# A change to a kernel

A Trainium2 kernel in raw Bass. Each change is traced through the code before it is run; then its result is given, and at the end why.

## The inputs

The reference program's inputs, by name, type and shape:

~~~text
L0_attn_x: float32 [16, 512, 128]
L0_attn_Wq: float32 [128, 128]
L0_attn_Wk: float32 [128, 128]
L0_attn_Wv: float32 [128, 128]
L0_attn_Wproj: float32 [128, 128]
L0_attn_lambda_q1: float32 [4]
L0_attn_lambda_k1: float32 [4]
L0_attn_lambda_q2: float32 [4]
L0_attn_lambda_k2: float32 [4]
L0_ffn_ln1_w: float32 [128]
L0_ffn_ln2_w: float32 [128]
L0_ffn_Wq: float32 [128, 128]
L0_ffn_Wk: float32 [128, 32]
L0_ffn_Wv: float32 [128, 32]
L0_ffn_Wo: float32 [128, 128]
L0_ffn_Wr: float32 [128, 8]
L0_ffn_Wg: float32 [8, 128, 256]
L0_ffn_Wu: float32 [8, 128, 256]
L0_ffn_Wd: float32 [8, 256, 128]
L1_attn_Wq: float32 [8, 128, 128]
L1_attn_bq: float32 [8, 128]
L1_attn_Wk: float32 [8, 128, 128]
L1_attn_bk: float32 [8, 128]
L1_attn_Wv: float32 [8, 128, 128]
L1_attn_bv: float32 [8, 128]
L1_attn_Wo: float32 [8, 128, 128]
L1_attn_bo: float32 [8, 128]
L1_attn_ln1_s: float32 [8, 128]
L1_attn_ln1_b: float32 [8, 128]
L1_attn_W1: float32 [8, 128, 512]
L1_attn_b1: float32 [8, 512]
L1_attn_W2: float32 [8, 512, 128]
L1_attn_b2: float32 [8, 128]
L1_attn_ln2_s: float32 [8, 128]
L1_attn_ln2_b: float32 [8, 128]
L1_ffn_fast_b: float32 [16, 16]
L1_ffn_w_fc: float32 [512, 128]
L1_ffn_w_proj: float32 [128, 512]
L1_ffn_u: float32 [512, 16]
L1_ffn_v: float32 [16, 128]
L1_ffn_gate: float32 []
~~~

## The kernel

This version passes the check below. Parts that the changes do not touch are left out, as marked.

~~~python
from contextlib import ExitStack
import concourse.bass as bass
from concourse import mybir
F32 = mybir.dt.float32
BF16 = mybir.dt.bfloat16
ALU = mybir.AluOpType
ACT = mybir.ActivationFunctionType
AX = mybir.AxisListType
P = 128
SEQ = 512
NT = SEQ // P
HD = 8
# ... lines 13 to 30 left out
def tile_of(T, b, t):
    return T[:, ds(NT * b + t, 1), :].rearrange("p a d -> p (a d)")
def grouped_attention(nc, C, XT, H, R, NB):
# ... lines 34 to 44 left out
    with ExitStack() as ctx:
        def sb(name, shape, dt=F32):
            return ctx.enter_context(nc.sbuf_tensor("ga_" + name, shape, dt))
# ... lines 48 to 96 left out
        one = sb("one", [P, 2, NT, E])
# ... lines 98 to 111 left out
        S = ctx.enter_context(nc.psum_tensor("ga_S", [P, 6, 512], F32))
        O = ctx.enter_context(nc.psum_tensor("ga_O", [P, 512], F32))
        M = ctx.enter_context(nc.psum_tensor("ga_M", [P, 512], F32))
# ... lines 115 to 187 left out
        def pe_program(pe):
# ... lines 189 to 221 left out
            def project_v(c):
                bank_free()
                for t in range(NT):
                    last = pe.matmul(M[:, t * 32:(t + 1) * 32], xnT[:, t * P:(t + 1) * P], wv[:, :],
                                     start=(t == 0), stop=(t == NT - 1), skip_group_check=True)
                last.then_inc(v_filled, 1)
                taken[0] = (v_taken, c + 1)
            def turn_max(c):
                bank_free()
                pe.wait_ge(shift_ready, c + 1)
                for t in range(NT):
                    last = pe.transpose(Mb[0:48, t * P:(t + 1) * P],
                                        mp[:, t, :, :, :].rearrange("p i j h -> p (i j h)"),
                                        C["identb"][:, :])
                last.then_inc(m_turned, 1)
                taken[0] = (mT_copied, c + 1)
            def turn_o(b, g):
                bank_free()
                pe.wait_ge(o_copied, 4 * b + g + 1)
                for t in range(NT):
                    last = pe.transpose(M[:, t * P:(t + 1) * P], oT[:, t * P:(t + 1) * P],
                                        C["ident"][:, :])
                last.then_inc(o_turned, 1)
                taken[0] = (o_used, 4 * b + g + 1)
            def turn_y(p):
                bank_free()
                pe.wait_ge(y_ready, p + 1)
                for t in range(NT):
                    last = pe.transpose(M[:, t * P:(t + 1) * P], y[:, t, :],
                                        C["ident"][:, :])
                last.then_inc(yT_filled, 1)
                taken[0] = (yT_copied, p + 1)
            def project_out(p):
                bank_free()
                for t in range(NT):
                    last = pe.matmul(M[:, t * P:(t + 1) * P], yT[:, t * P:(t + 1) * P], wout[:, :],
                                     start=(t == 0), stop=(t == NT - 1), skip_group_check=True)
                last.then_inc(proj_filled, 1)
                taken[0] = (sum_done, p + 1)
            def turn_h(r):
                bank_free()
                pe.wait_ge(row_ready, r + 1)
                for t in range(NT):
                    last = pe.transpose(M[:, t * P:(t + 1) * P], rows[:, r % 2, t, 0:P],
                                        C["ident"][:, :])
                last.then_inc(h_turned, 1)
                taken[0] = (h_copied, r + 1)
            def route(r):
                bank_free()
                for t in range(NT):
                    last = pe.matmul(M[:, t * E:(t + 1) * E], hT[:, t * P:(t + 1) * P], wr[:, :],
                                     start=(t == 0), stop=(t == NT - 1), skip_group_check=True)
                last.then_inc(logits_filled, 1)
                taken[0] = (logits_taken, r + 1)
            def rank(r):
                bank_free()
                pe.wait_ge(sel_ready, r + 1)
                pe.matmul(M[:, 0:NT * E], matsb[:, 0, :], sel[:, :, :], start=True, stop=False,
                          skip_group_check=True)
                for t in range(1, NT):
                    pe.matmul(M[:, t * E:NT * E], matsb[:, 1, :], sel[:, 0:NT - t, :], start=False,
                              stop=False, skip_group_check=True)
                for t in range(NT):
                    last = pe.matmul(M[:, NT * E:NT * E + E], matsb[:, 1, :], sel[:, t, :],
                                     start=False, stop=(t == NT - 1), skip_group_check=True)
                last.then_inc(ranks_filled, 1)
                taken[0] = (ranks_taken, r + 1)
            def operands(n, i, height):
# ... lines 290 to 295 stand in the diff
                    pe.wait_ge(m_loaded, 32 * (n // 8 + 1))
                max_before = u + 3 * AHEAD - 2
                if max_before <= LAST_MAX:
                    pe.wait_ge(max_taken, max_before + 1)
                else:
# ... lines 301 to 309 stand in the diff
                        bank = banks[:, i, :]
                        if part == 0:
                            o, cols, q0 = j * P, P, j * P
                        else:
                            o, cols = LATER[j]
                            o, q0 = o - 512 * part, SEQ - cols
                        last = pe.matmul(bank[:, o:o + cols], k[:, j * P:(j + 1) * P],
                                         q[:, q0:q0 + cols], start=(part > 0),
                                         stop=(part > 0 or j == 3), skip_group_check=True)
                last.then_inc(scored, 1)
            def max_scores(n, part):
                u = 3 * n + part
                if n % 8 == 0 and part == 0:
                    pe.wait_ge(q_loaded, 32 * (n // 8 + 1))
                    pe.wait_ge(k_loaded, 32 * (n // 8 + 1))
                score_before = u - 3 * AHEAD - 1
                if score_before >= 0:
                    pe.wait_ge(probs, score_before + 1)
                elif u >= 3:
# ... lines 329 to 337 stand in the diff
                        q, k = operands(n, i, KR)
                        k0, cols = (a * P, P) if part == 0 else (0, a * P)
                        last = pe.matmul(banks[:, i, o:o + cols], q[:, a * P:(a + 1) * P],
                                         k[:, k0:k0 + cols], start=(part > 0),
                                         stop=(part > 0 or a == 3), skip_group_check=True)
                last.then_inc(max_filled, 1)
            def weigh(n, rounds):
                for r in rounds:
                    j, off = r // 2, r % 2
                    for c in range(4):
                        o, cols = LATER[j] if off else (j * P, P)
                        q0 = SEQ - cols if off else j * P
                        last = pe.matmul(O[32 * c:32 * c + 32, q0:q0 + cols],
                                         V[:, (n // 4) % BUF, j, n % 4, :],
                                         PT[:, (2 * n + c // 2) % RING, c % 2, o:o + cols],
                                         start=(r == 1), stop=(r == 6), skip_group_check=True)
                return last
            pe.wait_ge(w_scaled, 1)
            pe.wait_ge(zeroed, 1)
            pe.wait_ge(ones_loaded, 32)
            for b in range(-3, NB + 2):
                p, c, c2, c3, r = b - 1, b + 1, b + 2, b + 3, b - 2
                for s in range(8):
                    n = 8 * b + s + 1
                    m = 8 * b + s + 1 + AHEAD
                    group = 4 * b + s // 2 - 1
                    attending, scanning = 0 <= n < 8 * NB, 0 <= m < 8 * NB and b > -2
                    weighing = 0 <= group < 4 * NB
                    if attending:
                        score(n, 0)
                    if s == 0 and exists(p):
                        turn_o(p, 2)
                    if s == 1 and exists(r):
                        turn_h(r)
                    if s == 2 and exists(p):
                        turn_o(p, 3)
                    if s == 3 and exists(r):
                        rank(r)
                    if s == 4 and exists(b):
                        turn_o(b, 0)
                    if s == 5 and exists(c):
                        turn_max(c)
                    if s == 6 and exists(b):
                        turn_o(b, 1)
                    if s == 7 and exists(c3):
                        project_qs(c3)
                    if scanning:
                        max_scores(m, 0)
                    if weighing and s % 2 == 0:
                        pe.wait_ge(probs, 6 * group + 6)
                        if group:
                            pe.wait_ge(o_copied, group)
                        weigh(group, EARLY[0])
                    if weighing and s % 2 == 1:
                        weigh(group, DIAG[0])
                    if attending:
                        score(n, 1)
                    if scanning:
# ... lines 396 to 414 left out
                    if scanning:
# ... lines 416 to 517 left out
        def pool_program(pool):
            def scales(c):
# ... lines 520 to 524 left out
                pool.tensor_tensor(rstd[:, 0, :], rstd[:, 0, :], C["half"][:, 0:NT], ALU.pow)
# ... lines 526 to 532 left out
                pool.tensor_tensor(rstd[:, 1, :], rstd[:, 1, :], C["half"][:, 0:NT], ALU.pow)
# ... lines 534 to 564 left out
            def make_rows(p):
# ... lines 566 to 568 left out
                pool.tensor_tensor(ss[:, :], ss[:, :], C["half"][:, 0:NT], ALU.pow)
# ... lines 570 to 574 left out
                pool.tensor_tensor(rows[:, p % 2, :, 0:P], H[:, 4 * p:4 * p + 4, :],
                                   ss[:, :].unsqueeze(2).to_broadcast([P, NT, P]), ALU.mult
# ... lines 577 to 613 left out
            for half in range(2):
                pool.wait_ge(scattered[half], 16 * 2 * NT * (NB // 2))
        def dve_program(v):
# ... lines 617 to 663 left out
            def take_max(n, part):
                u = 3 * n + part
                v.wait_ge(max_filled, u + 1)
                h = 2 * (n % 8)
                if part == 2:
                    v.tensor_reduce(bm[:, h:h + 2, 8], max_banks(u)[:, :, 0:256], AX.X, ALU.max
                                    ).then_inc(max_taken, 1)
                else:
                    v.tensor_reduce(bm[:, h:h + 2, 4 * part:4 * part + 4],
                                    max_banks(u).rearrange("p i (a n) -> p i a n", n=P), AX.X,
                                    ALU.max).then_inc(max_taken, 1)
# ... lines 675 to 699 left out
            def combine(b, g):
# ... lines 701 to 707 left out
                shares = rsum[:, :].rearrange("p (t c) -> p t c", t=NT).unsqueeze(3)
                last = v.tensor_tensor(lanes, o[:, :, 0:VD].rearrange("p (t c) d -> p t c d", t=NT),
                                       shares.to_broadcast([P, NT, 4, VD]), ALU.mult)
# ... lines 711 to 720 left out
            def choose(r):
# ... lines 722 to 735 left out
                v.tensor_tensor(one[:, :, :, :].rearrange("p j t e -> p (j t) e"),
                                C["iota8"][:, :].unsqueeze(1).to_broadcast([P, 2 * NT, E]),
                                topf[:, :, :].rearrange("p j t -> p (j t)").unsqueeze(2
                                ).to_broadcast([P, 2 * NT, E]), ALU.is_equal)
# ... lines 740 to 742 left out
            def place(r):
                v.wait_ge(ranks_filled, r + 1)
                v.tensor_tensor(pos[:, :, :], M[:, 0:NT * E].rearrange("p (t e) -> p t e", t=NT),
                                run[:, :].unsqueeze(1).to_broadcast([P, NT, E]), ALU.add)
# ... lines 747 to 757 left out
            def make_plan():
# ... lines 759 to 764 left out
                v.tensor_tensor(over[:, 0:16, :].rearrange("p k e -> p e k"),
                                n.unsqueeze(2).to_broadcast([P, E, 16]),
                                steps.unsqueeze(1).to_broadcast([P, E, 16]), ALU.is_gt)
                v.drain()
                v.tensor_reduce(tiles, over[:, 0:16, :].rearrange("p k e -> p e k"), AX.X, ALU.add)
                v.drain()
                v.tensor_tensor(over[:, 0:E, :], tiles.unsqueeze(1).to_broadcast([P, E, E]),
                                upto.rearrange("p (a e) -> p a e", a=E), ALU.mult)
                v.drain()
                v.tensor_reduce(below, over[:, 0:E, :], AX.X, ALU.add)
                v.drain()
                v.tensor_tensor(over[:, :, :], below.unsqueeze(1).to_broadcast([P, TILES, E]),
                                tile_no.unsqueeze(2).to_broadcast([P, TILES, E]), ALU.is_le)
                v.drain()
                v.tensor_reduce(plan[:, 1, :], over[:, :, :], AX.X, ALU.add)
                v.drain()
                v.tensor_tensor(over[:, :, :], over[:, :, :],
                                tiles.unsqueeze(1).to_broadcast([P, TILES, E]), ALU.mult)
                v.drain()
                v.tensor_reduce(plan[:, 0, :], over[:, :, :], AX.X, ALU.add)
                v.drain()
                v.tensor_tensor(plan[:, 0, :], tile_no, plan[:, 0, :], ALU.subtract)
                v.drain()
                v.tensor_scalar(plan[:, 0, :], plan[:, 0, :], float(SEQ), None, ALU.mult)
                v.drain()
                v.scalar_tensor_tensor(out=plan[:, 0, :], in0=plan[:, 1, :], scalar=float(REGION),
                                       in1=plan[:, 0, :], op0=ALU.mult, op1=ALU.add)
                v.drain()
                v.tensor_scalar(plan[:, 1, :], plan[:, 1, :], float(E - 1), None, ALU.min)
                v.drain()
                v.tensor_copy(R["plan"][:, :, :], plan[:, :, :]).then_inc(plan_ready, 1)
            def make_shares():
                e, w = R["share"][:, 0, :], R["share"][:, 1, :]
                v.wait_ge(gap_exp, 1)
                v.tensor_scalar(w, e, 1.0, None, ALU.add)
                v.drain()
                v.reciprocal(w, w)
                v.drain()
                v.tensor_tensor(e, e, w, ALU.mult)
                v.drain()
            measure(0)
            v.memset(mT[0:3, :], 1.0).then_inc(ones_made, 1)
            v.memset(V[:, :, :, :, :], 0.0)
            v.drain()
            v.memset(blank[:, 0:P], 0.0)
            v.memset(blank[:, P:ROW], 2.0 * NTOK)
            v.memset(V[:, :, :, :, VD:VD + 1], 1.0).then_inc(zeroed, 1)
            v.wait_ge(lead_loaded, 16 * 4)
            v.tensor_scalar(wq[:, :, :], wq[:, :, :], lnw[:, 0:1], None, ALU.mult)
            v.tensor_scalar(wk[:, :], wk[:, :], lnw[:, 0:1], None, ALU.mult)
            v.tensor_scalar(wv[:, :], wv[:, :], lnw[:, 0:1], None, ALU.mult).then_inc(w_scaled, 1)
            centre(0)
            v.wait_ge(w_loaded, 16 * 8)
            v.tensor_copy(run[:, :], first_row)
            v.tensor_copy(token[:, :], vecs[:, 88 + TILES:92 + TILES])
            v.tensor_scalar(wr[:, :], wr[:, :], ln2w[:, 0:1], None, ALU.mult)
            for b in range(-3, NB + 2):
                p, c, c2, c3, r = b - 1, b + 1, b + 2, b + 3, b - 2
# ... lines 823 to 830 stand in the diff
                        combine(p, 3)
                    if s == 3 and exists(r):
                        place(r)
                    if s == 4 and exists(b):
                        combine(b, 0)
                    if s == 6 and exists(b):
# ... lines 837 to 842 stand in the diff
                        split_q(c2)
                    if s == 0 and c2 == 0:
                        centre(1)
                    if s == 4 and exists(p):
                        add_out(p)
                    if s == 6 and exists(c3):
                        cosines(c3)
                    if s == 6 and c3 == 0:
                        measure(1)
                    if s == 7 and exists(c3):
                        rotate_k(c3)
                    if scanning:
                        take_max(m, 2)
                    if s == 0 and exists(c2):
                        split_k(c2)
                    if s == 0 and c2 == 0:
                        v.tensor_copy(matsb[:, :, :], mats[:, :, :])
                    if s == 1 and exists(r):
                        choose(r)
                    if s == 2 and 2 <= c3 < NB:
                        measure(c3)
                    if s == 3 and exists(c):
                        shift(c)
                if b == -2:
                    for m in range(AHEAD - 7):
                        for part in range(3):
                            take_max(m, part)
            make_plan()
            make_shares()
        def sp_program(sp):
            def store_q(c):
                sp.wait_ge(q_split, c + 1)
                if c >= 2:
                    sp.wait_ge(q_loaded, 32 * (c - 1))
                sp.dma_start(stq[c % 2, :, 0:3, :], partsQ[:, 0:1, :].to_broadcast([P, 3, SEQ])
                             ).then_inc(q_stored, 16)
                sp.dma_start(stq[c % 2, :, 3:5, :], partsQ[:, 1:2, :].to_broadcast([P, 2, SEQ])
                             ).then_inc(q_stored, 16)
                sp.dma_start(stq[c % 2, :, 5:6, :], partsQ[:, 2:3, :]).then_inc(q_stored, 16)
            def store_k(c):
                sp.wait_ge(k_split, c + 1)
                if c >= 2:
                    sp.wait_ge(k_loaded, 32 * (c - 1))
                sp.dma_start(stk[c % 2, :, 0:3, :], partsK[:, 0:3, :]).then_inc(k_stored, 16)
                sp.dma_start(stk[c % 2, :, 3:5, :], partsK[:, 0:2, :]).then_inc(k_stored, 16)
                sp.dma_start(stk[c % 2, :, 5:6, :], partsK[:, 0:1, :]).then_inc(k_stored, 16)
            def load_q(c):
                sp.wait_ge(q_stored, 48 * (c + 1))
                if c >= BUF:
                    sp.wait_ge(scored, 24 * (c - BUF + 1))
                for e in range(2):
                    sp.dma_start(qT[64 * e:64 * e + KR, c % BUF, :, :],
                                 stq[c % 2].rearrange("(p e d) s n -> e (d s) p n", e=2, d=HD)[e]
                                 ).then_inc(q_loaded, 16)
            def load_k(c):
                sp.wait_ge(k_stored, 48 * (c + 1))
                for e in range(2):
                    sp.dma_start(kT[64 * e:64 * e + KR, c % BUF, :, :],
# ... lines 901 to 926 left out
            for e in range(2):
                sp.dma_start(kT[64 * e + KR:64 * e + KR + 3, :, :, :].rearrange("p c g n -> p (c g) n"),
                             mT[0:3, :].unsqueeze(1).to_broadcast([3, BUF * KV, SEQ])
                             ).then_inc(ones_loaded, 16)
            sp.wait_ge(zeroed, 1)
            for k in range(SPARE):
                sp.dma_start(rows_of(xs, E * REGION + SEQ * k),
                             blank[:, :].unsqueeze(1).to_broadcast([P, NT, ROW])).then_inc(padded, 16)
# ... lines 935 to 945 left out
            for e in range(E):
                row = sp.value_load(R["pads"][0:1, e:e + 1], min_val=0, max_val=E * REGION)
                sp.dma_start(rows_of(xs, row), blank[:, :].unsqueeze(1).to_broadcast([P, NT, ROW])
                             ).then_inc(padded, 16)
            sp.wait_ge(padded, 16 * (SPARE + E))
        with nc.Block() as block:
            block.sync(sp_program)
            block.tensor(pe_program)
            block.scalar(act_program)
            block.gpsimd(pool_program)
            block.vector(dve_program)
    nc.clear_and_free_semaphores(own)
    nc.all_engine_barrier()
def diff_attention(nc, C, XT, NB):
# ... lines 960 to 964 left out
    def later(i):
# ... lines 966 to 968 left out
    with ExitStack() as ctx:
        def sb(name, shape, dt=F32):
            return ctx.enter_context(nc.sbuf_tensor("da_" + name, shape, dt))
# ... lines 972 to 1001 left out
        SX = ctx.enter_context(nc.psum_tensor("da_SX", [P, 2, 512], F32))
        SY = ctx.enter_context(nc.psum_tensor("da_SY", [P, 3, 512], F32))
        O = ctx.enter_context(nc.psum_tensor("da_O", [P, 512], F32))
        M = ctx.enter_context(nc.psum_tensor("da_M", [P, 2, 512], F32))
# ... lines 1006 to 1048 left out
        def pe_program(pe):
# ... lines 1050 to 1089 left out
            def project_v(c):
# ... lines 1091 to 1094 left out
                for t in range(NT):
                    last = pe.matmul(M[:, 0, t * P:(t + 1) * P], xnT[:, t * P:(t + 1) * P], w[:, 4, :],
                                     start=(t == 0), stop=(t == NT - 1), skip_group_check=True)
# ... lines 1098 to 1135 left out
            def project_out(p):
                pe.wait_ge(yT_copied, p + 1)
                for t in range(NT):
                    last = pe.matmul(M[:, 1, t * P:(t + 1) * P], yT[:, t * P:(t + 1) * P], wout[:, :],
                                     start=(t == 0), stop=(t == NT - 1), skip_group_check=True)
# ... lines 1141 to 1144 left out
            def score_diagonal(n):
# ... lines 1146 to 1151 left out
                for j in range(NT):
                    t = slice(j * P, (j + 1) * P)
                    pe.matmul(SX[:, 0, t], ka[:, t], qa[:, t], start=True, stop=True,
                              skip_group_check=True)
                    last = pe.matmul(SX[:, 1, t], kb[:, t], qb[:, t], start=True, stop=True,
                                     skip_group_check=True)
                last.then_inc(x_ready, 1)
            def score_later(n):
# ... lines 1160 to 1162 left out
                pe.matmul(SY[:, 1, 0:256], ka[:, P:2 * P], qa[:, 2 * P:SEQ], start=True, stop=True,
                          skip_group_check=True).then_inc(shared_half, 1)
                pe.matmul(SY[:, 2, 0:384], kb[:, 0:P], qb[:, P:SEQ], start=True, stop=True,
                          skip_group_check=True)
                pe.matmul(SY[:, 0, 0:384], ka[:, 0:P], qa[:, P:SEQ], start=True, stop=True,
                          skip_group_check=True)
                pe.matmul(SY[:, 2, 384:512], kb[:, 2 * P:3 * P], qb[:, 3 * P:SEQ], start=True,
                          stop=True, skip_group_check=True)
                pe.matmul(SY[:, 0, 384:512], ka[:, 2 * P:3 * P], qa[:, 3 * P:SEQ], start=True,
                          stop=True, skip_group_check=True)
                pe.wait_ge(shared_half, n + 1)
                pe.matmul(SY[:, 1, 256:512], kb[:, P:2 * P], qb[:, 2 * P:SEQ], start=True, stop=True,
                          skip_group_check=True).then_inc(y_scored, 1)
            def weigh(n, rounds):
                for r in rounds:
                    j, off = r // 2, r % 2
                    for c in range(4):
                        if off:
                            o, cols = later(c % 2)[j]
# ... lines 1182 to 1184 left out
                        last = pe.matmul(O[32 * c:32 * c + 32, q0:q0 + cols],
                                         V[:, (n // 4) % 2, j, 2 * (n % 4) + c % 2, :],
                                         PT[:, (2 * n + c // 2) % RING, c % 2, o:o + cols],
                                         start=(r == 1), stop=(r == 6), skip_group_check=True)
# ... lines 1189 to 1335 left out
        def pool_program(pool):
            def rsqrt_stats(c):
# ... lines 1338 to 1340 left out
                pool.tensor_tensor(rstd[:, :], rstd[:, :], C["half"][:, 0:NT], ALU.pow
# ... lines 1342 to 1350 left out
            def mask(n):
                pool.wait_ge(probs_x, n + 1)
                d = PT[:, n % RING, :, 0:512].rearrange("p i (j q) -> p i j q", j=NT)
                pool.affine_select(d, d, [[0, 2], [0, NT], [1, P]], ALU.is_ge, 0.0, base=0,
                                   channel_multiplier=-1).then_inc(masked, 1)
# ... lines 1356 to 1361 left out
            mask(0)
            for b in range(NB):
                c, c2 = b + 1, b + 2
                for m in range(8):
                    n = 8 * b + m + 1
                    if n < 8 * NB:
                        mask(n)
# ... lines 1369 to 1377 left out
        def dve_program(v):
# ... lines 1379 to 1424 left out
            def combine(b, g):
# ... lines 1426 to 1431 left out
                v.tensor_tensor(u[:, :, :, :].rearrange("p t c d -> p (t c) d"),
                                o.rearrange("p (a d) -> p a d", d=32)[:, :, 0:VD],
                                rsum[:, :, :].rearrange("p t c -> p (t c)").unsqueeze(2).to_broadcast(
# ... lines 1435 to 1511 left out
        def sp_program(sp):
# ... lines 1513 to 1515 left out
            def store_q(c):
# ... lines 1517 to 1519 left out
                sp.dma_start(stq[c % 2, :, 0:3, :], parts[:, Q, 0:1, :].to_broadcast([P, 3, SEQ])
                             ).then_inc(stored[Q], 16)
                sp.dma_start(stq[c % 2, :, 3:5, :], parts[:, Q, 1:2, :].to_broadcast([P, 2, SEQ])
# ... lines 1523 to 1531 left out
            def load(c, x, dram, T, half):
                if half == 0:
# ... lines 1534 to 1536 left out
                for e in range(2):
                    sp.dma_start(
                        T[64 * e:64 * e + KR, c % 2, 4 * half:4 * half + 4, :],
                        dram[c % 2].rearrange("(p e d) s n -> e (d s) p n", e=2, d=HD)[e][
                            :, 4 * half:4 * half + 4, :]
                    ).then_inc(loaded[x][half], 16)
# ... lines 1543 to 1547 left out
            for i in range(4):
                sp.dma_start(lam[:, i, :], C["lam_dram"][i].unsqueeze(0).to_broadcast([P, 4])
# ... lines 1550 to 1560 left out
        with nc.Block() as block:
            block.sync(sp_program)
            block.tensor(pe_program)
            block.scalar(act_program)
            block.gpsimd(pool_program)
            block.vector(dve_program)
# ... lines 1567 to 1578 left out
def expert_tiles(nc, C, R):
# ... lines 1580 to 1584 left out
    with ExitStack() as ctx:
        def sb(name, shape, dt=F32):
            return ctx.enter_context(nc.sbuf_tensor("moe_" + name, shape, dt))
        def ps(name, shape, dt=F32):
            return ctx.enter_context(nc.psum_tensor("moe_" + name, shape, dt))
# ... lines 1590 to 1601 left out
        D = ps("D", [P, 2, 512])
# ... lines 1603 to 1615 left out
        def pe_program(pe):
# ... lines 1617 to 1633 left out
            def down(j):
# ... lines 1635 to 1637 left out
                for t in range(NT):
                    for f in range(FC):
                        last = pe.matmul(D[:, j % 2, t * P:(t + 1) * P],
# ... lines 1641 to 1643 left out
                                         skip_group_check=True)
# ... lines 1645 to 1726 left out
        with nc.Block() as block:
            block.sync(sp_program)
            block.tensor(pe_program)
            block.scalar(act_program)
            block.gpsimd(pool_program)
            block.vector(dve_program)
    nc.clear_and_free_semaphores(own)
    nc.all_engine_barrier()
def collect(nc, C, XT, H, XC, R, NB):
    GR = 4
    own = []
    with ExitStack() as ctx:
        def sb(name, shape, dt=F32):
            return ctx.enter_context(nc.sbuf_tensor("tc_" + name, shape, dt))
# ... lines 1741 to 1750 left out
        M = ctx.enter_context(nc.psum_tensor("tc_M", [P, 2, 512], F32))
# ... lines 1752 to 1796 left out
        def pool_program(pool):
            def scale_first(b):
                pool.wait_ge(loaded[b % GR], 32 * (b // GR + 1))
                pool.tensor_tensor(g[:, b % GR, 0, :, :], g[:, b % GR, 0, :, :],
                                   R["share"][:, 1, NT * b:NT * b + NT].unsqueeze(2
                                   ).to_broadcast([P, NT, P]), ALU.mult).then_inc(first_scaled, 1)
            def scales(b):
# ... lines 1804 to 1808 left out
                pool.tensor_tensor(rstd[:, b % 2, :], rstd[:, b % 2, :], C["half"][:, 0:NT], ALU.pow)
# ... lines 1810 to 1855 left out
        with nc.Block() as block:
            block.sync(sp_program)
            block.tensor(pe_program)
            block.scalar(act_program)
            block.gpsimd(pool_program)
            block.vector(dve_program)
    nc.clear_and_free_semaphores(own)
    nc.all_engine_barrier()
def ternary_weights(nc, C, ctx):
    def sb(name, shape):
        return ctx.enter_context(nc.sbuf_tensor("ff_" + name, shape, F32))
    W = {"wfc": sb("wfc", [P, 4, P]), "wpr": sb("wpr", [P, 512]), "uT": sb("uT", [16, 512]),
# ... lines 1868 to 1871 left out
    return W, C["sems"].enter_context(nc.semaphore("ff_w_loaded"))
def load_ternary_weights(sp, C, W, w_loaded):
# ... lines 1874 to 1878 left out
    sp.dma_start(W["gate"][:, :], C["gate_dram"].to_broadcast([P, 1])).then_inc(w_loaded, 16)
def ternary_stage(nc, C, XT, XC, W, NB):
# ... lines 1881 to 1884 left out
    with ExitStack() as ctx:
        def sb(name, shape, dt=F32):
            return ctx.enter_context(nc.sbuf_tensor("ff_" + name, shape, dt))
        def ps(name, shape, dt=F32):
            return ctx.enter_context(nc.psum_tensor("ff_" + name, shape, dt))
        def sem(name):
            return C["sems"].enter_context(nc.semaphore("ff_" + name))
# ... lines 1892 to 1918 left out
        def pe_program(pe):
# ... lines 1920 to 1941 left out
            def down(b):
# ... lines 1943 to 1946 left out
                for t in range(NT):
                    for k in range(KC):
                        last = pe.matmul(Y[:, b % 2, t * P:(t + 1) * P],
                                         r2[:, b % 2, k, t * P:(t + 1) * P], wprT[:, k, :],
                                         start=(t == 0 and k == 0), stop=(k == KC - 1),
                                         skip_group_check=True)
# ... lines 1953 to 1983 left out
        def pool_program(pool):
            def rsqrt_stats(c):
# ... lines 1986 to 1989 left out
                pool.tensor_tensor(rstd[:, c % 2, :], rstd[:, c % 2, :], C["half"][:, 0:NT],
# ... lines 1991 to 2053 left out
        with nc.Block() as block:
            @block.sync
# ... lines 2056 to 2062 left out
            block.tensor(pe_program)
            block.scalar(act_program)
            block.gpsimd(pool_program)
            block.vector(dve_program)
BQ, BK, BV, BO, S1, B1, FB2, S2, B2, FB1, BQ1, BK1 = 0, 1, 2, 3, 4, 5, 6, 7, 8, 9, 13, 14
NPRM = 15
def linear_blocks(nc, C, XC, NBLK, NB):
# ... lines 2070 to 2073 left out
    with ExitStack() as ctx:
        def sb(name, shape, dt=F32):
            return ctx.enter_context(nc.sbuf_tensor("lb_" + name, shape, dt))
        def ps(name, shape, dt=F32):
            return ctx.enter_context(nc.psum_tensor("lb_" + name, shape, dt))
        def sem(name):
            return C["sems"].enter_context(nc.semaphore("lb_" + name))
# ... lines 2081 to 2187 left out
        def pe_program(pe):
# ... lines 2189 to 2280 left out
            def ternary(k):
# ... lines 2282 to 2286 left out
                if k == 1:
                    pe.wait_ge(fv_copied, 1)
                    pe.wait_ge(fk_ready, NG)
                    for t in range(KC):
                        last = pe.matmul(K[:, t * P:(t + 1) * P], W["uT"][:, t * P:(t + 1) * P],
                                         W["fv"][:, :], start=(t == 0), stop=(t == KC - 1),
                                         skip_group_check=True)
# ... lines 2294 to 2381 left out
        def pool_program(pool):
            def rsqrt_stats(i, ready, mv, out, done):
                pool.wait_ge(ready, i + 1)
                pool.tensor_tensor(out[:, :], mv[:, :, 1], eps[:, 0:1].to_broadcast([P, NT]), ALU.add)
                pool.drain()
                pool.tensor_tensor(out[:, :], out[:, :], C["half"][:, 0:NT], ALU.pow
# ... lines 2388 to 2426 left out
        def dve_program(v):
# ... lines 2428 to 2501 left out
            def ternary(k):
# ... lines 2503 to 2515 left out
                if k == 1:
                    v.tensor_tensor(ti, w, rcp[:, 0:KC].unsqueeze(2).to_broadcast([P, KC, P]),
# ... lines 2518 to 2525 left out
                if k == 2:
# ... lines 2527 to 2530 left out
                    v.drain()
                    v.tensor_tensor(w, ti, scl[:, 0:KC].unsqueeze(2).to_broadcast([P, KC, P]),
                                    ALU.mult)
                    v.drain()
                    v.wait_ge(low_filled, 1)
                    v.scalar_tensor_tensor(out=w.rearrange("p k n -> p (k n)"), in0=K[:, :],
                                           scalar=W["gate"][:, 0:1],
                                           in1=w.rearrange("p k n -> p (k n)"), op0=ALU.mult,
                                           op1=ALU.add).then_inc(wfc_ready, 1)
            steps(v, part, ternary)
        with nc.Block() as block:
            @block.sync
            def _(sp):
                sp.dma_start(prm[:, 0:BQ1, 0:NBLK], C["prm_dram"]).then_inc(prm_loaded, 16)
                def load(k, used):
                    if used:
                        sp.wait_ge(v_filled, NB * k)
                    sp.dma_start(wqkv[:, :, :], C["bqkv_dram"][k].rearrange(
                        "p (c n) -> p c n", c=3)).then_inc(wqkv_loaded, 16)
                    if used:
                        sp.wait_ge(o_filled, NB * k)
                    sp.dma_start(wo[:, :], C["bwo_dram"][k]).then_inc(wo_loaded, 16)
                    if used:
                        sp.wait_ge(h_filled, KC * NB * k)
                    sp.dma_start(w1[:, :, :], C["bw1_dram"][k].rearrange(
                        "p (c n) -> p c n", c=KC)).then_inc(w1_loaded, 16)
                    if used:
                        sp.wait_ge(ff_filled, KC * NB * k)
                    sp.dma_start(w2[:, :, :], C["bw2_dram"][k].rearrange(
                        "(c p) n -> p c n", p=P)).then_inc(w2_loaded, 16)
                load(0, False)
                load_ternary_weights(sp, C, C["ff_weights"], C["ff_loaded"])
                for k in range(1, NBLK):
                    load(k, True)
            block.tensor(pe_program)
            block.scalar(act_program)
            block.gpsimd(pool_program)
            block.vector(dve_program)
def layer_stack_kernel(nc, C):
    NB, NBLK = C["x_dram"].shape[0], C["bqkv_dram"].shape[0]
    NTILES = NB * NT
    with ExitStack() as sems, ExitStack() as ctx:
        def sb(name, shape, dt=F32):
            return ctx.enter_context(nc.sbuf_tensor(name, shape, dt))
        C = dict(C, sems=sems)
        XT = sb("XT", [P, NTILES, P])
        ident = sb("ident", [P, P])
        identb = sb("identb", [P, P], BF16)
        half = sb("half", [P, NT])
        rms_eps = sb("rms_eps", [P, 1])
        ln_eps = sb("ln_eps", [P, NT])
        iota8 = sb("iota8", [P, 8])
        R = {"slot": sb("slot", [P, 2, 2, NT], mybir.dt.uint32),
             "share": sb("share", [P, 2, NTILES]),
             "plan": sb("plan", [P, 2, TILES], mybir.dt.int32),
             "pads": sb("pads", [P, E], mybir.dt.int32),
             "xs": nc.dram_tensor("moe_xs", (E * REGION + SPARE * SEQ, ROW), F32, kind="Internal").ap(),
             "ys": nc.dram_tensor("moe_ys", (2 * NTOK, P), F32, kind="Internal").ap()}
        C = dict(C, ident=ident, identb=identb, half=half, ln_eps=ln_eps, rms_eps=rms_eps, iota8=iota8)
        const_loaded = ctx.enter_context(nc.semaphore("const_loaded"))
        masks_loaded = ctx.enter_context(nc.semaphore("masks_loaded"))
        with ExitStack() as actx:
            maskT = actx.enter_context(nc.sbuf_tensor("maskT", [P, 512], BF16))
            maskQ = actx.enter_context(nc.sbuf_tensor("maskQ", [P, 512], BF16))
            with nc.sbuf_tensor("masks", [P, 2, P], F32) as masks, nc.Block() as block:
                @block.sync
                def _(sp):
                    sp.dma_start(ident[:, :], C["ident_dram"]).then_inc(const_loaded, 16)
                    sp.dma_start(iota8[:, :], C["iota8_dram"]).then_inc(const_loaded, 16)
                    sp.dma_start(masks[:, :, :], C["masks_dram"]).then_inc(const_loaded, 16)
                    sp.wait_ge(const_loaded, 48)
                @block.vector
                def _(v):
                    v.memset(half[:, :], -0.5)
                    v.memset(ln_eps[:, :], LN_EPS)
                    v.memset(rms_eps[:, :], 2.0 ** -23)
                    v.wait_ge(const_loaded, 48)
                    v.tensor_copy(identb[:, :], ident[:, :])
                    for i, m in enumerate((maskT, maskQ)):
                        v.tensor_copy(m[:, :].rearrange("p (a n) -> p a n", a=NT),
                                      masks[:, i:i + 1, :].to_broadcast([P, NT, P]))
            A = dict(C, maskT=maskT, maskQ=maskQ)
            diff_attention(nc, A, XT, NB)
            H = actx.enter_context(nc.sbuf_tensor("H", [P, NTILES, P], F32))
            grouped_attention(nc, A, XT, H, R, NB)
            expert_tiles(nc, C, R)
            W, ff_loaded = ternary_weights(nc, C, actx)
            C = dict(C, ff_weights=W, ff_loaded=ff_loaded)
            with nc.sbuf_tensor("XC", [P, NB, SEQ], F32) as XC:
                collect(nc, C, XT, H, XC, R, NB)
                linear_blocks(nc, C, XC, NBLK, NB)
                ternary_stage(nc, C, XT, XC, W, NB)
def kernel(**inputs):
    import numpy as np
    import concourse.bacc as bacc
    from concourse.bass_utils import run_bass_kernel_spmd
    i = {k: np.ascontiguousarray(v) for k, v in inputs.items()}
    B, T, D = i["L0_attn_x"].shape
    f = np.float32
    inv = (1.0 / f(10000.0) ** (np.arange(0, HD, 2, dtype=f) / f(HD))).astype(f)
    ang = np.outer(np.arange(T, dtype=f), inv).astype(f)
    c, s = np.cos(ang).astype(f), np.sin(ang).astype(f)
    other_half = np.arange(P) ^ 4
    in_turn = (16 * np.arange(8).reshape(2, 4).T.reshape(-1, 1) + np.arange(16)).reshape(-1)
    wq, wk = i["L0_attn_Wq"].T[:, in_turn], i["L0_attn_Wk"].T[:, in_turn]
    def by_head(a):
        return np.tile(a.T, (P // HD, 1))
    later = np.where(np.arange(P)[:, None] > np.arange(P)[None, :], f(BIG), f(0))
    masks = np.stack([later, later.T], 1)
    def columns(name, n):
        a = i["L1_attn_" + name]
        return a.reshape(a.shape[0], n, P).transpose(2, 1, 0)
    prm = np.concatenate([columns(n, 1) for n in
                          ("bq", "bk", "bv", "bo", "ln1_s", "ln1_b", "b2", "ln2_s", "ln2_b")]
                         + [columns("b1", 4)], 1)
    arrays = {
        "x": i["L0_attn_x"],
        "ident": np.eye(P, dtype=f),
        "iota8": np.tile(np.arange(8, dtype=f), (P, 1)),
        "masks": masks,
        "lam": np.stack([i["L0_attn_lambda_" + n] for n in ("q1", "k1", "q2", "k2")]),
        "a_w": np.stack([wq, wq[:, other_half], wk, wk[:, other_half], i["L0_attn_Wv"].T], 1),
        "a_rope": np.stack([by_head(np.concatenate([c, c], 1)), by_head(np.concatenate([s, -s], 1))], 1),
        "heads": np.kron(np.eye(P // HD, dtype=f), np.ones((HD, HD), f)),
        "a_wout": i["L0_attn_Wproj"].T,
        "g_wq": np.stack([i["L0_ffn_Wq"], i["L0_ffn_Wq"][:, other_half]], 1),
        "g_wk": np.concatenate([i["L0_ffn_Wk"], i["L0_ffn_Wk"][:, other_half[:32]]], 1),
        "g_wv": i["L0_ffn_Wv"],
        "g_rope": np.stack([by_head(np.concatenate([c, c], 1)), by_head(np.concatenate([-s, s], 1))], 1),
        "k_rope": np.concatenate([by_head(np.concatenate([c, c], 1))[:32],
                                  by_head(np.concatenate([-s, s], 1))[:32]], 0),
        "pair_sum": np.tile(np.eye(32, dtype=f), (2, 1)),
        "g_wout": i["L0_ffn_Wo"],
        "ln1w": i["L0_ffn_ln1_w"].reshape(P, 1),
        "ln2w": i["L0_ffn_ln2_w"].reshape(P, 1),
        "wr": i["L0_ffn_Wr"],
        "route_mats": np.stack([np.triu(np.ones((P, P), f), 1), np.ones((P, P), f)], 1),
        "route_vecs": np.concatenate([np.tile(np.concatenate(
            [REGION * np.arange(E), SEQ * np.arange(16), np.arange(TILES),
             np.tril(np.ones((E, E))).reshape(-1)]), (P, 1)),
            np.arange(P)[:, None] + P * np.arange(NT)[None, :]], 1).astype(f),
        "experts": np.stack([i["L0_ffn_Wg"], i["L0_ffn_Wu"],
                             i["L0_ffn_Wd"].reshape(8, 2, P, P).transpose(0, 2, 1, 3).reshape(8, P, 256)], 2),
        "prm": prm,
        "bqkv": np.concatenate([i["L1_attn_" + n] for n in ("Wq", "Wk", "Wv")], 2),
        "bwo": i["L1_attn_Wo"],
        "bw1": i["L1_attn_W1"],
        "bw2": i["L1_attn_W2"],
        "wfc": i["L1_ffn_w_fc"].reshape(4, P, P).transpose(1, 0, 2),
        "wpr": i["L1_ffn_w_proj"],
        "uT": i["L1_ffn_u"].T,
        "fbT": i["L1_ffn_fast_b"].T,
        "v": i["L1_ffn_v"],
        "gate": i["L1_ffn_gate"].reshape(1, 1),
    }
    nc = bacc.Bacc("TRN2", target_bir_lowering=False, num_devices=1)
    C, feed = {"lambda_init": 0.8 - 0.6 * float(np.exp(-0.3))}, {}
    for name, a in arrays.items():
        a = np.ascontiguousarray(a)
        feed[name + "_dram"] = a
        C[name + "_dram"] = nc.dram_tensor(name + "_dram", a.shape, F32,
                                           kind="ExternalInput").ap()
    C["out_dram"] = nc.dram_tensor("out_dram", (B, T, D), F32, kind="ExternalOutput").ap()
    layer_stack_kernel(nc, C)
    r = run_bass_kernel_spmd(nc, [feed], core_ids=[0])
    return r.results[0]["out_dram"]
~~~

## The check

Each version is built for the chip and then run in the instruction-level simulator with its race detector on. The run must end, and the outputs must be finite and agree with the reference within bounds. A version can fail by a data race, a semaphore race, a deadlock, NaN or inf, wrong values, a read of memory that it has not written, or a refusal by the build. The simulator fills memory that was never written with NaN and refuses most reads of bytes that still belong to an earlier tile.

## Change 1, to the kernel above

~~~diff
--- before.py
+++ after.py
@@ -290,6 +290,13 @@
                 pair, buf = n % 8, (n // 8) % BUF
                 r = slice(64 * i, 64 * i + height)
                 return qT[r, buf, pair, :], kT[r, buf, pair // 2, :]
+            def mask(banks, turned):
+                for i, half in ((0, 0), (1, 1), (0, 1), (1, 0)):
+                    r = slice(64 * half, 64 * half + 64)
+                    pe.matmul(banks[:, i, :].rearrange("p (a n) -> p a n", a=NT)[:, :, r],
+                              turned[r, 0:P],
+                              C["identb"][r, r].unsqueeze(1).to_broadcast([64, NT, 64]),
+                              start=(i == half), stop=False, skip_group_check=True)
             def score(n, part):
                 u = 3 * n + part
                 if n % 8 == 0 and part == 0:
@@ -301,9 +308,7 @@
                     pe.wait_ge(probs, u - 2)
                 banks = score_banks(u)
                 if part == 0:
-                    for i in range(2):
-                        pe.matmul(banks[:, i, :], C["identb"][:, :], C["maskT"][:, :],
-                                  start=True, stop=False, skip_group_check=True)
+                    mask(banks, C["maskQ"])
                 for j in ((0, 1, 2, 3), (0, 2), (1,))[part]:
                     for i in range(2):
                         q, k = operands(n, i, KR + 3)
@@ -329,9 +334,7 @@
                     pe.wait_ge(max_taken, u - 2)
                 banks = max_banks(u)
                 if part == 0:
-                    for i in range(2):
-                        pe.matmul(banks[:, i, :], C["identb"][:, :], C["maskQ"][:, :], start=True,
-                                  stop=False, skip_group_check=True)
+                    mask(banks, C["maskT"])
                 for a, o in ((0, 0), (1, P), (2, 2 * P), (3, 3 * P)) if part == 0 else (
                         (3, 0), (1, 3 * P)) if part == 1 else ((2, 0),):
                     for i in range(2):
@@ -823,8 +826,6 @@
                 for s in range(8):
                     m = 8 * b + s + 1 + AHEAD
                     scanning = 0 <= m < 8 * NB and b > -2
-                    if scanning:
-                        take_max(m, 0)
                     if s == 0 and exists(p):
                         combine(p, 2)
                     if s == 2 and exists(p):
@@ -837,6 +838,8 @@
                         combine(b, 1)
                     if s == 7 and exists(c3):
                         sines(c3)
+                    if scanning:
+                        take_max(m, 0)
                     if scanning:
                         take_max(m, 1)
                     if s == 0 and exists(c2):
~~~

### Trace

1. Hunks in order.
 - Hunk 1 adds `mask(banks, turned)` to the PE program: four matmuls that write PSUM `S` banks through `banks[:, i, :]` and read `turned[r, 0:P]` and `C["identb"][r, r]`.
 - Hunk 2 replaces the two whole-bank mask matmuls of `score` part 0 by `mask(banks, C["maskQ"])`.
 - Hunk 3 does the same in `max_scores` part 0 with `C["maskT"]`.
 - Hunk 4 removes `take_max(m, 0)` from the head of a DVE step.
 - Hunk 5 puts it back after `combine`, `place` and `sines`, just before `take_max(m, 1)`. Semaphores: `max_filled`, `max_taken`.

2. Is the mask value the same? The old score mask was `identb.T @ maskT = maskT`. The new matmul has stationary `turned[r, 0:P]`, 64 by 128, and moving `identb[r, r]`, a 64 by 64 identity repeated NT = 4 times. It yields out[m, a, n] = turned[64·half + n, m], placed at column 128a + 64·half + n, so each 128-column block receives the transpose of `turned`. The host builds `np.stack([later, later.T], 1)`, and the setup loop copies index 0 to `maskT` and index 1 to `maskQ`, each repeated over four blocks. `score` passes `maskQ`, and `later.T` transposed is `later`, the old value. `max_scores` passes `maskT`, whose transpose is the old `maskQ`. The swapped names are right. Both halves together give all 512 columns: blocks 0–63 and 64–127, times four.

3. Are the written-bits right? The order is (0,0), (1,1), (0,1), (1,0) with `start=(i == half)`.
 - Bank 0, (0,0): start is true; the bits of the whole bank clear, and the half-0 columns are written and set.
 - Bank 1, (1,1): start is true; that bank clears, and the half-1 columns are written.
 - Bank 0, (0,1): start is false; the half-1 columns have clear bits, so they are overwritten, not added to old scores.
 - Bank 1, (1,0): start is false, half-0 columns, clear bits, overwritten.
 The Trainium skill (PSUM) gives exactly this: a first matmul clears bits over the 2 KiB bank in the quadrants it writes, and later ones overwrite where a bit is clear. The output has all 128 partitions because the stationary has 128 columns, so all four quadrants are cleared. A strided output sets bits only on the columns it addresses, so (0,0) leaves half 1 clear. The part-0 scores, with `start=(part > 0)` false, then add onto 512 set columns. This closes, stale data included.

4. Operand legality.
 - Output: `[P, NT, 64]`, inner step 1, block step 128, within one 2 KiB bank; 256 columns are under 512.
 - Stationary and moving: bf16, both on partitions 0–63 or both on 64–127, starts at 0 or 64.
 - The moving operand has a middle step of 0 on a free dim, and its partition dim stays dim 0. Shapes are 4·64 on both sides.
 - Integer indexing followed by `rearrange` and a slice is ordinary: `stq[c % 2].rearrange(...)` and `o.rearrange(...)[:, :, 0:VD]` are of that form.
 `maskT`, `maskQ` and `identb` are written by the setup block's vector program before that block ends, so no first read is early. `actx` holds the masks through `grouped_attention`.

5. Do different row tiles meet in one bank? The score matmuls tie row half i to bank i (`slice(64 * i, 64 * i + height)`). Now (0,1) writes bank 0 from rows 64–127, and (1,0) writes bank 1 from rows 0–63. The Trainium skill (PSUM) warns that two row tiles may not write one bank at the same time. Tracing the four, each with N = 256:
 - (0,0) on rows 0–63, bank 0, and (1,1) on rows 64–127, bank 1, may run side by side in different banks.
 - (0,1) needs rows 64–127, which (1,1) streams through. (0,0), issued before (1,1) and of equal length, ends no later than it, since the Trainium skill (TensorE) says matmuls start and end in program order. So (0,1) meets no running write to bank 0.
 - (1,0) starts no earlier than (0,1), which waited for (1,1)'s rows, so bank 1 is no longer being streamed to.
 - The first score, i = 0, uses rows 0–63 and so follows (1,0) there; (0,1), the last foreign writer of bank 0, was issued before (1,0) and ends no later. The score of i = 1 uses rows 64–127 and bank 1; it starts after the score of i = 0, which itself followed (1,0), the last foreign writer of bank 1.
 In the order (0,0), (0,1) the two tiles would have met; the chosen interleaving keeps a same-tile matmul between each pair. The margin rests on streaming order, so some doubt about strict checking remains, but no overlap follows from the code.

6. Can the move of `take_max(m, 0)` form a cycle? Who needs it? In `score(n, 2)`, u = 3n + 2, so `max_before` = 3n + 3·AHEAD = 3m, which is precisely `take_max(m, 0)`. For `score(n, 0)` it is 3m − 2, and for `score(n, 1)` it is 3m − 1, both of the previous DVE step.
 `max_scores(m, 0)` waits for `probs` ≥ 3n, or for `max_taken` ≥ 3m − 2 in the early case, again the earlier step.
 What now stands ahead on DVE?
 - s = 0: `combine(p, 2)`; its PE partner `turn_o(p, 2)` is issued before `max_scores(m, 0)`.
 - s = 2, 4, 6: the same with `turn_o`.
 - s = 3: `place(r)` waits `ranks_filled`; `rank(r)` is also before `max_scores(m, 0)` and needs `sel_ready` from `choose` at s = 1.
 - s = 7: `project_qs(c3)` is before `max_scores(m, 0)`.
 So PE supplies each input before it needs anything from the moved call. The waits at the top of `combine` and in `sines` are left out; a wait there on work after `score(n, 2)` would be needed for a cycle, and none is shown.

7. Trips for the counts. At b = −1, s = 0, m = AHEAD − 7; the b = −2 tail has taken m up to AHEAD − 8, so `max_filled` runs on without a gap. In a middle step the order of increments is still 3m + 1, 3m + 2, 3m + 3. In the last steps `scanning` is false for both removed and added calls. `max_taken` therefore has one producer and the same sequence.

8. Does the move break a DVE hazard? `take_max(m, 0)` writes `bm[:, h:h + 2, 0:4]` and `take_max(m, 1)` writes columns 4:8, disjoint. The call reads banks that PE cannot refill before `max_taken`. `shift(c)` still follows in the same step. `place` reads `M`, not `S`. What follows the previous step's tail directly, for instance `combine(b, 0)` after `shift(c)`, no longer has a reduce between them, yet when `scanning` is false that adjacency already exists within the code. The buffers in the printed lines (`lanes`, `rsum`, `pos`, `run`) are not `bm`.

9. Weighing: values, bits, operand shapes, counts and waits close. The riskiest new access is (0,1), rows 64–127 writing bank 0; it closes on the order `((0, 0), (1, 1), (0, 1), (1, 0))`, which puts a matmul of its own row tile between it and (0,0). Second is the hidden wait in `sines` or `combine`. The forecast is a pass.

Verdict before the run: it passes the check (chance of passing: 77 in 100).

### Result

The version failed with a data race.

~~~text
PsumBankConflict: PSUM bank conflict (core 0): PE WRITE(ga_S) and the earlier PE WRITE(ga_S) both use PSUM bank 2, partitions 0-31, and nothing orders them: the earlier instruction is PE instruction #4212 and engine PE is only synchronized with PE instructions through #4210. PSUM collision: two Tensor Engine matmuls from different row tiles (stationary operands at SBUF partitions 0 and 64, tiling mode 64x128) write the same PSUM bank quadrant (partitions 0-127 and 0-127) without ordering. The PE array runs different row tiles of one tiling mode concurrently; on trn2 this is NRT error 1004 (PSUM_COLLISION) at 4 or more fp32 columns per matmul and silently wrong sums at 1-2 columns.
Prior Instruction I-9269 :  PE Matmult wait:S[ga_k_loaded]>=32 out=[dt.float32@ga_S_set+1024:[[3072, 128], [128, 4], [1, 64]]] in=[dt.bfloat16@identb_set:[[128, 64], [0, 4], [1, 64]], dt.bfloat16@maskT_set:[[512, 64], [1, 128]]] start_tensor_calc=True stop_tensor_calc=False tile_size=(64, 128) tile_position=(0, 0) 
Current Instruction I-9271 :  PE Matmult out=[dt.float32@ga_S_set+1088:[[3072, 128], [128, 4], [1, 64]]] in=[dt.bfloat16@identb_set+8256:[[128, 64], [0, 4], [1, 64]], dt.bfloat16@maskT_set+32768:[[512, 64], [1, 128]]] start_tensor_calc=False stop_tensor_calc=False tile_size=(64, 128) tile_position=(64, 0) 
~~~

## Trying a fix

Step 5 found these two row tiles but closed them on streaming order. The message refuses that: PE #4212, `mask`'s (0,0) at position (0, 0), and (0,1) at (64, 0) share bank 2, synchronized only through #4210. A repair by waits must order both pairs and the scores, without dropping the halves.

~~~diff
--- before.py
+++ after.py
@@ -291,11 +291,16 @@
                 r = slice(64 * i, 64 * i + height)
                 return qT[r, buf, pair, :], kT[r, buf, pair // 2, :]
+            mask_pairs = [0]
             def mask(banks, turned):
-                for i, half in ((0, 0), (1, 1), (0, 1), (1, 0)):
-                    r = slice(64 * half, 64 * half + 64)
-                    pe.matmul(banks[:, i, :].rearrange("p (a n) -> p a n", a=NT)[:, :, r],
-                              turned[r, 0:P],
-                              C["identb"][r, r].unsqueeze(1).to_broadcast([64, NT, 64]),
-                              start=(i == half), stop=False, skip_group_check=True)
+                for pair in (((0, 0), (1, 1)), ((0, 1), (1, 0))):
+                    for i, half in pair:
+                        r = slice(64 * half, 64 * half + 64)
+                        last = pe.matmul(banks[:, i, :].rearrange("p (a n) -> p a n", a=NT)[:, :, r],
+                                         turned[r, 0:P],
+                                         C["identb"][r, r].unsqueeze(1).to_broadcast([64, NT, 64]),
+                                         start=(i == half), stop=False, skip_group_check=True)
+                    last.then_inc(C["half_masked"], 1)
+                    mask_pairs[0] += 1
+                    pe.wait_ge(C["half_masked"], mask_pairs[0])
             def score(n, part):
                 u = 3 * n + part
@@ -2593,4 +2598,5 @@
         const_loaded = ctx.enter_context(nc.semaphore("const_loaded"))
         masks_loaded = ctx.enter_context(nc.semaphore("masks_loaded"))
+        half_masked = ctx.enter_context(nc.semaphore("half_masked"))
         with ExitStack() as actx:
             maskT = actx.enter_context(nc.sbuf_tensor("maskT", [P, 512], BF16))
@@ -2613,5 +2619,5 @@
                         v.tensor_copy(m[:, :].rearrange("p (a n) -> p a n", a=NT),
                                       masks[:, i:i + 1, :].to_broadcast([P, NT, P]))
-            A = dict(C, maskT=maskT, maskQ=maskQ)
+            A = dict(C, maskT=maskT, maskQ=maskQ, half_masked=half_masked)
             diff_attention(nc, A, XT, NB)
             H = actx.enter_context(nc.sbuf_tensor("H", [P, NTILES, P], F32))
~~~

Each pair ends in an increment that PE awaits: the first wait orders the bank's second mask half, the second orders the scores. Matmuls complete in order, so the increment on the pair's last covers both, as `scored` already does. Each awaited increment was issued before its wait, so no cycle forms. The new semaphore has one producer and outlives the stage. Remaining risks are the semaphore total and a fault from the moved `take_max(m, 0)` that the race hid; both look modest. Chance of passing: 84 in 100.

The patched version passed the check.

The run confirms that waiting on `half_masked` after each pair removes the reported race; no chip ran it. This cures the fault and keeps the split and the moved `take_max(m, 0)`. It gives up the overlap between the two mask pairs, and between the second pair and the first scores. Both callers go through `mask`, so no other place needs mending. The two waits were not tested apart.

## Why change 1 failed

The Trainium skill (PSUM) decides the case: different row tiles may not access one bank at the same time, and software must order them. Before the change the mask used all 128 rows of `identb`, and the scores tied row half i to bank i. The skill gives error 1004 or wrong sums for writes that really meet; whether these overlap on a chip, with a matmul between them, is not settled.

The trace in hindsight. Step 5 went wrong. It found the right pair, then closed it with "(0,0), issued before (1,1) and of equal length, ends no later than it" and "(0,1) meets no running write to bank 0". Freed rows were taken for finished writes. Program-order completion puts the end of (0,0) before the end of (1,1), but not before (0,1) begins; the Trainium skill (TensorE) says the drain of one matmul overlaps the fill of the next. The PSUM page the step cited asks for synchronization, which `mask` lacked.

The same reasoning closed (1,1) against (1,0) and the mask against the first scores. These had the same unordered form, and the patched version puts a wait before each. Step 9's "it closes on the order" and its forecast fall with it.

Steps 2 and 3 recount correctly. Step 6's arithmetic holds, and the patched version passes with the moved `take_max(m, 0)`. Step 8 partly rested on an adjacency that it said is already in the code; for `combine(b, 0)` after `shift(c)` that depends on `AHEAD`, which is not printed, and it would be no proof.

To carry over. When a full-height matmul is split into row halves, list the row tile of every write to each PSUM bank; two row tiles of one tiling mode that write the same bank quadrant need a wait or an explicit drain between them, and a matmul issued between them is neither.
